# Sparse expert phase: the token-block transpose moves from the tensor engine to quadrant DMAs plus a vector-engine 32x32 transpose, with the expert weights reordered to match

A Trainium2 kernel in raw Bass, reviewed for correctness before it was run.

## The reference

~~~python
import numpy as np
import jax
import jax.numpy as jnp
def _softmax(x, axis=-1):
    return jax.nn.softmax(x, axis=axis)
def _gelu(x):
    return jax.nn.gelu(x, approximate=True)
def _silu(x):
    return jax.nn.silu(x)
def _sigmoid(x):
    return jax.nn.sigmoid(x)
def _layernorm(x, axis=-1, eps=1e-05):
    m = jnp.mean(x, axis=axis, keepdims=True)
    v = jnp.var(x, axis=axis, keepdims=True)
    return (x - m) / jnp.sqrt(v + eps)
def _scatter_add(tgt, idx, src, axis=0):
    return tgt.at[idx].add(src)
def _segment_sum(src, seg, n):
    return jax.ops.segment_sum(src, seg, n)
kernel_name = 'mk_decoder_preln_d1_seqx_r4_10c95d'
def setup_inputs(seed: int=0):
    np.random.seed(seed)
    _w = jnp.asarray
    def _rec_inputs():
        import jax
        import jax.numpy as jnp
        _rk = jax.random.key(seed)
        x = 0.0001212 + 1 * jax.random.normal(jax.random.fold_in(_rk, 1), (16, 128, 512), jnp.float32)
        _lenS = 128 - jax.random.randint(jax.random.fold_in(_rk, 7), (16,), 0, max(1, 128 // 4) + 1, jnp.int32)
        _lenS2 = 128 - jax.random.randint(jax.random.fold_in(_rk, 8), (16,), 0, max(1, 128 // 4) + 1, jnp.int32)
        _ctx_2048P = jax.random.normal(jax.random.fold_in(_rk, 11), (16, 16, 512), jnp.float32)
        _ctx_2048c = jax.random.dirichlet(jax.random.fold_in(_rk, 511), 0.3 * jnp.ones((16,), jnp.float32), (16, 128))
        _ctx_2048t = jnp.einsum('bsk,bkd->bsd', _ctx_2048c, _ctx_2048P)
        _ctx_2048t = _ctx_2048t * jax.lax.rsqrt(jnp.mean(jnp.square(_ctx_2048t)) + 1e-12) * 0.953939
        ctx_2048 = 0.000173663 + 1.0001 * (_ctx_2048t + 0.3 * jax.random.normal(jax.random.fold_in(_rk, 611), (16, 128, 512), jnp.float32))
        return (x, ctx_2048)
    x, ctx_2048 = _rec_inputs()
    def _L0_attn_setup():
        import jax, jax.numpy as jnp
        import numpy as np
        B, T, D_MODEL = (2, 512, 512)
        N_HEADS, D_HEAD = (16, 128)
        MAX_SEQ_LEN = 512
        LOGIT_SOFTCAP = 50.0
        EPS = 1e-06
        def precompute_rope(dim, max_seq_len, theta=10000.0):
            freqs = 1.0 / theta ** (np.arange(0, dim, 2, dtype=np.float32) / dim)
            t = np.arange(max_seq_len, dtype=np.float32)
            angles = np.outer(t, freqs)
            return (jnp.asarray(np.cos(angles)), jnp.asarray(np.sin(angles)))
        def rmsnorm(x, w):
            return x * jax.lax.rsqrt(jnp.mean(x * x, axis=-1, keepdims=True) + EPS) * w
        def apply_rope(x, cos, sin):
            n = x.shape[1]
            x1, x2 = (x[..., ::2], x[..., 1::2])
            c = cos[:n][None, :, None, :]
            s = sin[:n][None, :, None, :]
            out = jnp.stack([x1 * c - x2 * s, x1 * s + x2 * c], axis=-1)
            return out.reshape(x.shape)
        key = jax.random.key(seed)
        ks = jax.random.split(key, 6)
        x = jax.random.normal(ks[0], (B, T, D_MODEL), dtype=jnp.float32)
        wq = 0.02 * jax.random.normal(ks[1], (N_HEADS * D_HEAD, D_MODEL), dtype=jnp.float32)
        wk = 0.02 * jax.random.normal(ks[2], (N_HEADS * D_HEAD, D_MODEL), dtype=jnp.float32)
        wv = 0.02 * jax.random.normal(ks[3], (N_HEADS * D_HEAD, D_MODEL), dtype=jnp.float32)
        wo = 0.02 * jax.random.normal(ks[4], (D_MODEL, N_HEADS * D_HEAD), dtype=jnp.float32)
        q_norm_w = jnp.ones((D_HEAD,), dtype=jnp.float32)
        k_norm_w = jnp.ones((D_HEAD,), dtype=jnp.float32)
        rope_cos, rope_sin = precompute_rope(D_HEAD, MAX_SEQ_LEN)
        return {'x': x, 'wq': wq, 'wk': wk, 'wv': wv, 'wo': wo, 'q_norm_w': q_norm_w, 'k_norm_w': k_norm_w, 'rope_cos': rope_cos, 'rope_sin': rope_sin}
    _L0_attn_all = _L0_attn_setup()
    _L0_attn_in = {k: v for k, v in _L0_attn_all.items() if k in ('wq', 'wk', 'wv', 'wo', 'q_norm_w', 'k_norm_w', 'rope_cos', 'rope_sin')}
    del _L0_attn_all
    def _L0_xattn_setup():
        import jax, jax.numpy as jnp
        import numpy as np
        B_DIM, T_DIM, C_DIM = (16, 256, 512)
        def _wkv(w, u, k, v):
            Bn, Tn, Cn = k.shape
            NEG_INF = jnp.float32(-1e+38)
            def step(carry, kv_t):
                p, q, o = carry
                kt, vt = kv_t
                no = jnp.maximum(o, u + kt)
                A = jnp.exp(o - no)
                E = jnp.exp(u + kt - no)
                y = (A * p + E * vt) / (A * q + E)
                no2 = jnp.maximum(w + o, kt)
                A2 = jnp.exp(w + o - no2)
                E2 = jnp.exp(kt - no2)
                return ((A2 * p + E2 * vt, A2 * q + E2, no2), y)
            init = (jnp.zeros((Bn, Cn), k.dtype), jnp.zeros((Bn, Cn), k.dtype), jnp.full((Bn, Cn), NEG_INF, k.dtype))
            kT = jnp.moveaxis(k, 1, 0)
            vT = jnp.moveaxis(v, 1, 0)
            _, yT = jax.lax.scan(step, init, (kT, vT))
            return jnp.moveaxis(yT, 0, 1)
        key = jax.random.key(seed)
        k1, k2, k3, k4 = jax.random.split(key, 4)
        w = -jnp.exp(jax.random.normal(k1, (C_DIM,), jnp.float32))
        u = jax.random.normal(k2, (C_DIM,), jnp.float32)
        k = jax.random.normal(k3, (B_DIM, T_DIM, C_DIM), jnp.float32)
        v = jax.random.normal(k4, (B_DIM, T_DIM, C_DIM), jnp.float32)
        return {'B': B_DIM, 'T': T_DIM, 'C': C_DIM, 'w': w, 'u': u, 'k': k, 'v': v}
    _L0_xattn_all = _L0_xattn_setup()
    _L0_xattn_in = {k: v for k, v in _L0_xattn_all.items() if k in ('w', 'u')}
    del _L0_xattn_all
    def _L0_ffn_setup():
        import jax, jax.numpy as jnp
        import numpy as np
        H, I, E, TOP_K = (512, 352, 16, 6)
        IS = 704
        NORM_TOPK_PROB = False
        def _silu_and_mul(gate_up):
            d = gate_up.shape[-1] // 2
            g, u = (gate_up[..., :d], gate_up[..., d:])
            return jax.nn.silu(g) * u
        key = jax.random.key(seed)
        ks = jax.random.split(key, 6)
        s = 0.02
        return {'x': jax.random.normal(ks[0], (1, 512, H), jnp.float32), 'gate_w': jax.random.normal(ks[1], (E, H), jnp.float32) * s, 'w1': jax.random.normal(ks[2], (E, 2 * I, H), jnp.float32) * s, 'w2': jax.random.normal(ks[3], (E, H, I), jnp.float32) * s, 'shared_w1': jax.random.normal(ks[4], (2 * IS, H), jnp.float32) * s, 'shared_w2': jax.random.normal(ks[5], (H, IS), jnp.float32) * s}
    _L0_ffn_all = _L0_ffn_setup()
    _L0_ffn_in = {k: v for k, v in _L0_ffn_all.items() if k in ('gate_w', 'w1', 'w2', 'shared_w1', 'shared_w2')}
    del _L0_ffn_all
    return {'x': x, 'ctx_2048': ctx_2048, 'L0_attn_wq': _L0_attn_in['wq'], 'L0_attn_wk': _L0_attn_in['wk'], 'L0_attn_wv': _L0_attn_in['wv'], 'L0_attn_wo': _L0_attn_in['wo'], 'L0_attn_q_norm_w': _L0_attn_in['q_norm_w'], 'L0_attn_k_norm_w': _L0_attn_in['k_norm_w'], 'L0_attn_rope_cos': _L0_attn_in['rope_cos'], 'L0_attn_rope_sin': _L0_attn_in['rope_sin'], 'L0_xattn_w': _L0_xattn_in['w'], 'L0_xattn_u': _L0_xattn_in['u'], 'L0_ffn_gate_w': _L0_ffn_in['gate_w'], 'L0_ffn_w1': _L0_ffn_in['w1'], 'L0_ffn_w2': _L0_ffn_in['w2'], 'L0_ffn_shared_w1': _L0_ffn_in['shared_w1'], 'L0_ffn_shared_w2': _L0_ffn_in['shared_w2']}
def reference(x, ctx_2048, L0_attn_wq, L0_attn_wk, L0_attn_wv, L0_attn_wo, L0_attn_q_norm_w, L0_attn_k_norm_w, L0_attn_rope_cos, L0_attn_rope_sin, L0_xattn_w, L0_xattn_u, L0_ffn_gate_w, L0_ffn_w1, L0_ffn_w2, L0_ffn_shared_w1, L0_ffn_shared_w2):
    import jax
    import jax.numpy as jnp
    def _L0_attn_ref(x, wq, wk, wv, wo, q_norm_w, k_norm_w, rope_cos, rope_sin):
        import jax, jax.numpy as jnp
        import numpy as np
        B, T, D_MODEL = (2, 512, 512)
        N_HEADS, D_HEAD = (16, 128)
        MAX_SEQ_LEN = 512
        LOGIT_SOFTCAP = 50.0
        EPS = 1e-06
        def precompute_rope(dim, max_seq_len, theta=10000.0):
            freqs = 1.0 / theta ** (np.arange(0, dim, 2, dtype=np.float32) / dim)
            t = np.arange(max_seq_len, dtype=np.float32)
            angles = np.outer(t, freqs)
            return (jnp.asarray(np.cos(angles)), jnp.asarray(np.sin(angles)))
        def rmsnorm(x, w):
            return x * jax.lax.rsqrt(jnp.mean(x * x, axis=-1, keepdims=True) + EPS) * w
        def apply_rope(x, cos, sin):
            n = x.shape[1]
            x1, x2 = (x[..., ::2], x[..., 1::2])
            c = cos[:n][None, :, None, :]
            s = sin[:n][None, :, None, :]
            out = jnp.stack([x1 * c - x2 * s, x1 * s + x2 * c], axis=-1)
            return out.reshape(x.shape)
        Bx, Tx, _ = x.shape
        scale = D_HEAD ** (-0.5)
        q = (x @ wq.T).reshape(Bx, Tx, N_HEADS, D_HEAD).transpose(0, 2, 1, 3)
        k = (x @ wk.T).reshape(Bx, Tx, N_HEADS, D_HEAD).transpose(0, 2, 1, 3)
        v = (x @ wv.T).reshape(Bx, Tx, N_HEADS, D_HEAD).transpose(0, 2, 1, 3)
        q = rmsnorm(q, q_norm_w)
        k = rmsnorm(k, k_norm_w)
        q = apply_rope(q, rope_cos, rope_sin)
        k = apply_rope(k, rope_cos, rope_sin)
        scores = jnp.einsum('bhtd,bhsd->bhts', q, k) * scale
        scores = LOGIT_SOFTCAP * jnp.tanh(scores / LOGIT_SOFTCAP)
        mask = jnp.triu(jnp.ones((Tx, Tx), dtype=bool), k=1)
        scores = jnp.where(mask[None, None], -jnp.inf, scores)
        attn = jax.nn.softmax(scores, axis=-1)
        out = jnp.einsum('bhts,bhsd->bhtd', attn, v)
        out = out.transpose(0, 2, 1, 3).reshape(Bx, Tx, N_HEADS * D_HEAD)
        return out @ wo.T
    def _L0_xattn_ref(B, T, C, w, u, k, v):
        import jax, jax.numpy as jnp
        import numpy as np
        B_DIM, T_DIM, C_DIM = (16, 256, 512)
        def _wkv(w, u, k, v):
            Bn, Tn, Cn = k.shape
            NEG_INF = jnp.float32(-1e+38)
            def step(carry, kv_t):
                p, q, o = carry
                kt, vt = kv_t
                no = jnp.maximum(o, u + kt)
                A = jnp.exp(o - no)
                E = jnp.exp(u + kt - no)
                y = (A * p + E * vt) / (A * q + E)
                no2 = jnp.maximum(w + o, kt)
                A2 = jnp.exp(w + o - no2)
                E2 = jnp.exp(kt - no2)
                return ((A2 * p + E2 * vt, A2 * q + E2, no2), y)
            init = (jnp.zeros((Bn, Cn), k.dtype), jnp.zeros((Bn, Cn), k.dtype), jnp.full((Bn, Cn), NEG_INF, k.dtype))
            kT = jnp.moveaxis(k, 1, 0)
            vT = jnp.moveaxis(v, 1, 0)
            _, yT = jax.lax.scan(step, init, (kT, vT))
            return jnp.moveaxis(yT, 0, 1)
        return _wkv(w, u, k, v)
    def _L0_ffn_ref(x, gate_w, w1, w2, shared_w1, shared_w2):
        import jax, jax.numpy as jnp
        import numpy as np
        H, I, E, TOP_K = (512, 352, 16, 6)
        IS = 704
        NORM_TOPK_PROB = False
        def _silu_and_mul(gate_up):
            d = gate_up.shape[-1] // 2
            g, u = (gate_up[..., :d], gate_up[..., d:])
            return jax.nn.silu(g) * u
        B, S, Hd = x.shape
        xf = x.reshape(-1, Hd)
        T = xf.shape[0]
        shared_out = _silu_and_mul(xf @ shared_w1.T) @ shared_w2.T
        logits = xf @ gate_w.T
        probs = jax.nn.softmax(logits.astype(jnp.float32), axis=-1)
        routing_weights, selected = jax.lax.top_k(probs, TOP_K)
        if NORM_TOPK_PROB:
            routing_weights = routing_weights / routing_weights.sum(-1, keepdims=True)
        combine = jnp.zeros((T, E), jnp.float32).at[jnp.arange(T)[:, None], selected].add(routing_weights).astype(x.dtype)
        gate_up = jnp.einsum('th,eoh->teo', xf, w1)
        act = _silu_and_mul(gate_up)
        moe_out = jnp.einsum('te,tei,ehi->th', combine, act, w2)
        return (moe_out + shared_out).reshape(B, S, Hd)
    x = x + _L0_attn_ref(_layernorm(x, axis=-1), L0_attn_wq, L0_attn_wk, L0_attn_wv, L0_attn_wo, L0_attn_q_norm_w, L0_attn_k_norm_w, L0_attn_rope_cos, L0_attn_rope_sin)
    x = x + _L0_xattn_ref(16, 128, 512, L0_xattn_w, L0_xattn_u, _layernorm(x, axis=-1), ctx_2048)
    x = x + _L0_ffn_ref(_layernorm(x, axis=-1), L0_ffn_gate_w, L0_ffn_w1, L0_ffn_w2, L0_ffn_shared_w1, L0_ffn_shared_w2)
    return x
_drawn_inputs = setup_inputs
def setup_inputs(seed=0):
    import zlib
    import numpy as np
    out = dict(_drawn_inputs(seed))
    spreads = {'L0_attn_q_norm_w': (1.0, 0.6), 'L0_attn_k_norm_w': (1.0, 0.6)}
    factors = {'L0_ffn_gate_w': 8.0,
     'L0_ffn_w1': 7.157,
     'L0_ffn_w2': 7.185,
     'L0_ffn_shared_w1': 8.0,
     'L0_ffn_shared_w2': 8.0}
    for name, (base, spread) in spreads.items():
        noise = np.random.default_rng([zlib.crc32(name.encode()), seed]).standard_normal(out[name].shape)
        drawn = base * np.exp(spread * noise) if base else spread * noise
        out[name] = jnp.asarray(drawn.astype(out[name].dtype))
    for name, factor in factors.items():
        out[name] = (out[name] * factor).astype(out[name].dtype)
    return out
~~~

## The kernel before

This version passed the check below.

Parts that the change does not touch are left out, as marked.

~~~python
from contextlib import ExitStack
import concourse.bass as bass
from concourse import mybir
F32 = mybir.dt.float32
F32R = mybir.dt.float32r
I32 = mybir.dt.int32
ACT = mybir.ActivationFunctionType
ALU = mybir.AluOpType
AX = mybir.AxisListType
P = 128
B, T, D = 16, 128, 512
NH, DH = 16, 128
E, TOPK, I = 16, 6, 352
NE = E + 2
KC = D // P
HG = 2
NG = NH // HG
HB = B // 2
IP = 384
IC = IP // P
NQ = B // 2
NBLK = (B * T * TOPK + E * (P - 1)) // P
NTAB = NBLK + 1
DW = D + E
NSH = (NE - E) * B
CW = 2 * I + E
WCOLS = KC * CW + IC * D
PIECE = WCOLS // HB
QK_COLS, V_COLS = KC * 512, KC * 256
W2_AT = KC * CW
NFOLD = 12
NSTEP_B = NG * B
LN_EPS, RMS_EPS = 1e-5, 1e-6
SCALE, CAP = DH ** -0.5, 50.0
NEG = -1e38
TERMS = ((0, 0), (0, 1), (1, 0))
def wait(eng, sem, count):
    if not isinstance(count, int) or count > 0:
        eng.wait_ge(sem, count)
def build(nc, x, ctxT, weights, qw, kw, cos, sin, wkv_w, wkv_u, gateT, out):
    xT_att = nc.dram_tensor("xT_att", (B, P, 2 * D), F32, kind="Internal").ap()
    xT_ffn = nc.dram_tensor("xT_ffn", (B, P, 2 * D), F32, kind="Internal").ap()
    w_split = nc.dram_tensor("w_split", (NG, 2, P, WCOLS), F32, kind="Internal").ap()
    xg = nc.dram_tensor("xg", (NBLK * P, DW), F32, kind="Internal").ap()
    xn_rows = nc.dram_tensor("xn_rows", (10, P, D), F32, kind="Internal").ap()
    yg = nc.dram_tensor("yg", (NBLK * P, D), F32, kind="Internal").ap()
    with ExitStack() as ctx:
        def sb(name, shape, dt=F32):
            return ctx.enter_context(nc.sbuf_tensor(name, shape, dt))
        def sem(name):
            return ctx.enter_context(nc.semaphore(name))
        xres = sb("xres", [P, B, D])
        w_hl = [sb("w_hi", [P, 2, WCOLS], F32R), sb("w_lo", [P, 2, WCOLS], F32R)]
        raw = sb("raw", [P, 2, PIECE])
        xT = sb("xT", [P, 2, 2, D], F32R)
        ident = sb("ident", [P, P])
        expo = sb("expo", [P, 4])
        st6 = sb("st6", [P, 2, 2, 6])
        mv = sb("mv", [P, 2, 2, 2])
        rstd = sb("rstd", [P, 2, 2])
# ... lines 61 to 68 left out
        def seg(name):
            return sb(name, [P, KC * 2, T + 1])
        kS, oS, a2, e2, e2v, pS, qS, wrst = (seg(n) for n in ("kS", "oS", "a2", "e2", "e2v", "pS", "qS", "wrst"))
        dE, aA, vS = (sb(n, [P, KC * 2, T]) for n in ("dE", "aA", "vS"))
        wcol = sb("wcol", [P, KC])
        ucol, nucol = sb("ucol", [P, KC]), sb("nucol", [P, KC])
        gate = sb("gate", [P, KC, E])
        gate_hl = sb("gate_hl", [P, KC, 2, E], F32R)
        early = ctx.enter_context(ExitStack())
        def sb_early(name, shape, dt=F32):
            return early.enter_context(nc.sbuf_tensor(name, shape, dt))
        xn = sb_early("xn", [P, 2, DW])
        qkT = sb_early("qkT", [P, 512])
        vE = sb_early("vE", [P, 4, HG, 130])
# ... lines 83 to 87 left out
        th, ex, on = (sb_early(n, [P, 256])[:, :] for n in ("th", "ex", "on"))
        blank = sb_early("blank", [P, DW])[:, :]
        def flat(t):
            return t[:, :, :].rearrange("p a b -> p (a b)")
        cos_in, sin_in = flat(kS)[:, 0:NH * DH // 2], flat(oS)[:, 0:NH * DH // 2]
        qw_in, kw_in = flat(dE)[:, 0:DH], flat(aA)[:, 0:DH]
        bank = [ctx.enter_context(nc.psum_tensor(f"bank{i}", [P, 512], F32)) for i in range(8)]
# ... lines 95 to 115 left out
        def ln_norm(act, k, b, slot, to):
            act.wait_ge(nm_done, k + 1)
            for j in range(2):
                act.activation(to[:, j, 0:D], xres[:, b + j, :], ACT.Identity, bias=nmean[:, slot, j:j + 1],
                               scale=rstd[:, slot, j:j + 1]).then_inc(ln_done, 1)
        def transposes(pe, out, src, done):
            for c in range(KC):
                last = pe.transpose(out[:, c * P:(c + 1) * P], src(c), ident[:, :])
            last.then_inc(done, 1)
        def piece_act(act, even, par, gpar, at):
            act.wait_ge(piece_in[par], 8 * even + 16 - 8 * NSIDE)
# ... lines 127 to 134 left out
        trA, hiA, loA, stA, tabs = sem("trA"), sem("hiA"), sem("loA"), [sem("stA0"), sem("stA1")], sem("tabs")
        flat_tile = lambda t: t.rearrange("p h n -> p (h n)").bitcast(F32)
        READY = 4
        NSIDE = 6
# ... lines 139 to 145 left out
        S_, VO_, Y_, R_, O_, QT_ = bank[2:8]
        V_, OT_ = VO_[:, 0:256], VO_[:, 256:512]
        heads = lambda ap: ap.rearrange("p (h n) -> p h n", h=HG)
        early.close()
        xnB = sb("xnB", [P, B, DW])
        lg = pr = xnB[:, :, D:DW]
        tg, hid = sb("tg", [P, I])[:, :], sb("hid", [P, IP])[:, :]
        a1 = tg
# ... lines 154 to 195 left out
        scattered = [sem(f"scattered{i}") for i in range(4)]
        x_in, y_st = [sem("x_in0"), sem("x_in1")], [sem("y_st0"), sem("y_st1")]
        trS, xs_hi, xs_lo, y_out = sem("trS"), sem("xs_hi"), sem("xs_lo"), sem("y_out")
        g_in = [sem(f"g_in{b}") for b in range(B)]
        rounds = sem("rounds")
# ... lines 201 to 203 left out
        counts = R_
        xin = [flat(qS)[:, 0:DW], flat(pS)[:, 0:DW]]
        ysb = [flat(a2)[:, 0:D], flat(e2)[:, 0:D]]
        GATE, UP, HT_, YS, YF, TX_ = bank[0:2], bank[2:4], bank[4], bank[6:8], bank[5:7], bank[7]
        SHARED_AT = NG * HB
        NZERO = NBLK
        FIRST_AT = SHARED_AT + 2 * HB
        SPLIT = NSTEP_B // 2
        side = [flat(t)[:, 0:PIECE] for t in (a2, e2, e2v, pS, qS, vS)]
        first_src = [raw[:, 0, :], raw[:, 1, :]] + side
        side_in = ring_in + fT_in
        first_at_ = lambda n: slice(n * PIECE, (n + 1) * PIECE)
        xT_first = [xT[:, 0], xT[:, 1], stage[:, 0], stage[:, 1]]
        bank_first = [bank[2], bank[4], bank[6], bank[7]]
        PITCH = 11
        NLATE = 5
        cj = lambda t, j: t[:, :, :].rearrange("p (c j) t -> p j c t", j=2)[:, j, :, :]
        lnf = lambda j: e2v[:, KC * j:KC * (j + 1), 1:T + 1]
        y_of = lambda c, j: pS[:, 2 * c + j, 0:T]
        def pieces_of(s):
            if not isinstance(s, int) or s < SPLIT - HB:
# ... lines 225 to 242 left out
        def rec_pe(pe, w, at):
# ... lines 244 to 246 left out
            if at == "end" and r == 1 and front:
# ... lines 248 to 250 left out
                wait(pe, res_done, 2 * q - 2)
                transposes(pe, R_, lambda c: lnf(0)[:, c, :], trK)
            if at == "mid" and r == 2 and front:
                pe.wait_ge(ln_done, 2 * call_front(q) + 2)
                pe.wait_ge(kT_in, 2 * q + 1)
                transposes(pe, R_, lambda c: lnf(1)[:, c, :], trK)
            if at == "end" and r == 2 and far and 2 * (k - 1) >= NFOLD:
                pe.wait_ge(kT_in, 2 * min(q, NQ - 1) + 2)
                pe.wait_ge(hiW, 2 * k)
                pe.wait_ge(loW, 2 * k)
                for j in range(2):
                    at = 2 * j * E
                    for c in range(KC):
                        pe.matmul(R_[:, at:at + 2 * E], stage[:, j, 0, c * P:(c + 1) * P],
                                  gate_hl[:, c, :, :].rearrange("p a e -> p (a e)"), start=c == 0, stop=False)
                    for c in range(KC):
                        last = pe.matmul(R_[:, at:at + E], stage[:, j, 1, c * P:(c + 1) * P], gate_hl[:, c, 0, :],
                                         start=False, stop=c == KC - 1)
                    last.then_inc(lg_done, 1)
            if at == "mid" and r == 3 and back:
                pe.wait_ge(y_done, k + 1)
                pe.wait_ge(kT_in, 2 * min(q, NQ - 1) + 2)
                wait(pe, lg_in, k - NFOLD // 2)
                transposes(pe, R_, lambda c: y_of(c, 0), trY)
            if at == "mid" and r == 4 and back:
                pe.wait_ge(res_done, 2 * k + 1)
                transposes(pe, R_, lambda c: y_of(c, 1), trY)
            if at == "mid" and r == 8 and back:
                pe.wait_ge(res_done, 2 * k + 2)
                pe.wait_ge(ln_done, 2 * call_back(k) + 1)
                transposes(pe, R_, lambda c: rows_of(k)[:, 0, c * P:(c + 1) * P], trX)
            if at == "mid" and r == 10 and back:
                pe.wait_ge(ln_done, 2 * call_back(k) + 2)
                pe.wait_ge(loW, 2 * k + 1)
                transposes(pe, R_, lambda c: rows_of(k)[:, 1, c * P:(c + 1) * P], trX)
        def rec_act(act, w, at):
            p, r = w // PITCH, w % PITCH
            q, k = p, p - 1
            front, back, far = 0 <= p < NQ, 0 <= k < NQ, 0 <= k - 1 < NQ
            def norm(call, b, slot, j, out, src):
                act.wait_ge(nm_done, call + 1)
                act.activation(out, src(xres[:, b + j, :]), ACT.Identity, bias=nmean[:, slot, j:j + 1],
                               scale=rstd[:, slot, j:j + 1]).then_inc(ln_done, 1)
            by_chunk = lambda row: row.rearrange("p (c t) -> p c t", c=KC)
            if r == 0 and front:
                j = 0 if at == "first" else 1
# ... lines 297 to 301 left out
            if at == "first" and r in (7, 8) and back:
                j = r - 7
                if j == 0:
                    if k < NLATE:
                        wait(act, rows_st, 16 * k)
                    else:
                        act.wait_ge(acc_done, NSTEP_B)
                        act.wait_ge(xg_zero, 32 * NZERO)
                norm(call_back(k), 2 * k, 1, j, rows_of(k)[:, j, 0:D], lambda row: row)
            if (r, at) in ((9, "first"), (10, "second")) and back:
                j = r - 9
# ... lines 313 to 332 left out
            if r in (6, 7):
# ... lines 334 to 338 left out
                act.activation(aA[:, seg_c, :], dE[:, seg_c, :], ACT.Relu, bias=ucol[:, c:c + 1]).then_inc(amin, 1)
                act.wait_ge(amin, KC * q + c + 1)
                act.activation(dE[:, seg_c, :], dE[:, seg_c, :], ACT.Relu, scale=-1.0,
                               bias=nucol[:, c:c + 1]).then_inc(emin, 1)
            if at == "first" and r == 8:
                act.activation(aA[:, :, :], aA[:, :, :], ACT.Exp, scale=-1.0).then_inc(aA_done, 1)
            if at == "second" and r == 8:
                act.wait_ge(emin, KC * q + KC)
                act.activation(dE[:, :, :], dE[:, :, :], ACT.Exp, scale=-1.0).then_inc(dE_done, 1)
            if at == "second" and r == 9:
# ... lines 349 to 395 left out
        def rec_dve(dve, w):
# ... lines 397 to 411 left out
            if r == 5 and front:
                dve.wait_ge(a2_done, KC * q + KC)
                dve.wait_ge(e2_done, q + 1)
                dve.tensor_tensor_scan(flat(qS), flat(a2), flat(e2), 0.0, ALU.mult, ALU.add).then_inc(qscan, 1)
# ... lines 416 to 478 left out
        def behind(s, fw, b, n):
            if isinstance(s, int):
                return place_of(s - n)[:2]
            return (fw, b - n) if b >= n else (1 - fw, b - n + HB)
        def first(pe, par, fw, half, out, done, cols=I):
            n = 0
            for c in range(KC):
                for a, w in TERMS:
# ... lines 487 to 489 left out
                    n += 1
            last.then_inc(done, 1)
        def second(pe, bw, out):
            n = 0
# ... lines 494 to 641 left out
        NAB = 12
# ... lines 643 to 656 left out
        ROUNDS_BY = 3 * B + 9
        ROUTE_AT = 20
        COUNT_AT = 22
        with nc.Block() as block:
            @block.sync
            def _(sp):
# ... lines 663 to 686 left out
                def step(s, at4, fw, b, g):
# ... lines 688 to 705 left out
                    if not isinstance(s, int) or s < SPLIT:
                        if isinstance(s, int) and s == 0:
                            sp.wait_ge(consts, 6)
                            sp.wait_ge(piece_lo, 1)
                        at = bass.ds(b * PIECE, PIECE)
                        wait(sp, split_st, 32 * s)
                        for h in range(2):
                            sp.dma_start(w_split[bass.ds(g, 1), h, :, at].rearrange("o p c -> (o p) c"),
                                         w_hl[h][:, fw, at].bitcast(F32)).then_inc(split_st, 16)
                    if B <= s < B + NZERO:
                        sp.dma_start(xg[bass.ds((s - B) * P, P), :], blank).then_inc(xg_zero, 16)
                        sp.dma_start(yg[bass.ds((s - B) * P, P), :], blank[:, 0:D]).then_inc(xg_zero, 16)
                    if isinstance(s, int) and s >= SPLIT - 4:
                        i = s - SPLIT
# ... lines 720 to 794 left out
            def _(pe):
                pe.wait_ge(consts, 3)
                for n in range(READY):
                    pe.wait_ge(ln_done, n + 1)
                    transposes(pe, bank_first[n], lambda c: xn[:, n % 2, c * P:(c + 1) * P], trA)
                def ahead_of(s):
                    if s < NSTEP_B + 2:
# ... lines 802 to 810 left out
                def step(s, at4, fw, b, g):
# ... lines 812 to 815 left out
                    if front:
# ... lines 817 to 831 left out
                        n = 0
                        for c in range(KC):
                            for a, w in TERMS:
                                last = pe.matmul(bank[par][:, :], xT[:, par, a, c * P:(c + 1) * P],
# ... lines 836 to 843 left out
                    if mid:
                        pe.wait_ge(k_out, s)
                        pe.wait_ge(rot_done, 2 * s)
                        transposes(pe, QT_, lambda c: rot[:, c * P:(c + 1) * P], t_done)
                    if front:
                        if isinstance(s, int) and s == 0:
# ... lines 850 to 853 left out
                        n = 0
                        for c in range(KC):
                            for a, w in TERMS:
                                at = QK_COLS + c * 256
# ... lines 858 to 899 left out
                    if row_tile(s) is not None:
# ... lines 901 to 903 left out
                        wait(pe, loA, n)
                        transposes(pe, R_, lambda c: xn[:, n % 2, c * P:(c + 1) * P], trA)
                    if rec:
                        rec_pe(pe, s - SPLIT, "end")
# ... lines 908 to 934 left out
                    if t == COUNT_AT:
                        pe.wait_ge(lg_in, NQ - NFOLD // 2)
                        pe.wait_ge(selg_done, 1)
                        pe.wait_ge(tables, 3)
                        pe.matmul(counts[:, 0:B * E], tri, flat(eq), start=True, stop=True)
                        pe.matmul(counts[:, B * E:2 * B * E], ones, flat(eq), start=True, stop=True)\
                            .then_inc(sums_done, 1)
                    if t == COUNT_AT + 3:
                        block_rows(pe)
                    if front:
                        if t > 1:
                            first(pe, par, fw, 1, UP[par], u_done)
                            hook(slots[1])
                        if t == 0:
                            hook(slots[1])
                    if back:
                        pe.wait_ge(hT_hi, t)
                        pe.wait_ge(hT_lo, t)
                        if t == 1:
                            pe.wait_ge(acc_done, NSTEP_B)
                            pe.wait_ge(piece_hi, SHARED_AT + HB)
                            pe.wait_ge(piece_lo, SHARED_AT + HB)
                        wait(pe, added, t - 2)
                        second(pe, shared_of(t - 1)[0], YS[1 - par])
                    if t == 1:
                        hook(slots[1])
                shared(pe, shared_step)
                def transposed(par, done):
                    transposes(pe, TX_, lambda c: xin[par][:, c * P:(c + 1) * P], done)
                def first_at(par, at, half_, out_, done):
                    n = 0
                    for c in range(KC):
                        for a, w in TERMS:
                            last = pe.matmul(out_[:, 0:I], xT[:, par, a, c * P:(c + 1) * P],
                                             flat(w_hl[w])[:, bass.ds(at + (c * CW + half_ * (I + E)), I)],
                                             start=n == 0, stop=n == 11)
                            n += 1
                    last.then_inc(done, 1)
                def second_at(at, out_):
                    n = 0
                    for c in range(IC):
                        for a, w in TERMS:
                            last = pe.matmul(out_[:, :], hT[:, a, c * P:(c + 1) * P],
                                             flat(w_hl[w])[:, bass.ds(at + (W2_AT + c * D), D)],
                                             start=n == 0, stop=n == 3 * IC - 1)
                            n += 1
                    last.then_inc(yF_done, 1)
                def block_step(i, par, front, nxt, load, back, last_at=None):
                    at = None
                    if front:
                        at = pe.value_load(w_at[0:1, bass.ds(i, 1)], min_val=0, max_val=WCOLS)
                        pe.wait_ge(xs_hi, i + 1)
                        pe.wait_ge(xs_lo, i + 1)
                        first_at(par, at, 0, GATE[par], g_done)
                    if back:
                        pe.wait_ge(hid_done, NSH + i)
                        hidden_transposes(pe, HT_)
                    if nxt:
                        pe.wait_ge(x_in[1 - par], 8 * (i + 1 - (1 - par)) + 16)
                        transposed(1 - par, trS)
                    if front:
                        first_at(par, at, 1, UP[par], u_done)
                    if back:
                        if last_at is None:
                            last_at = pe.value_load(w_at[0:1, bass.ds(i - 1, 1)], min_val=0, max_val=WCOLS)
                        pe.wait_ge(hT_hi, NSH + i)
                        pe.wait_ge(hT_lo, NSH + i)
                        second_at(last_at, YF[1 - par])
                    return at
                pe.wait_ge(table_out, 5)
                pe.wait_ge(added, NSH)
                pe.wait_ge(x_in[0], 16)
                transposed(0, trS)
                block_step(0, 0, True, True, True, False)
                with pe.Fori(1, NBLK - 3, 2) as i:
                    at = block_step(i, 1, True, True, True, True)
                    block_step(pe.snap(i + 1), 0, True, True, True, True, at)
                at = block_step(NBLK - 2, 1, True, True, False, True)
                at = block_step(NBLK - 1, 0, True, False, False, True, at)
                block_step(NBLK, 1, False, False, False, True, at)
            @block.scalar
            def _(act):
                def first_piece(n):
                    if n < 2:
                        act.wait_ge(piece_in[n], 16)
                    else:
                        act.wait_ge(side_in[n - 2], 16)
                    act.activation(w_hl[0][:, 0, first_at_(n)], first_src[n], ACT.Copy).then_inc(piece_hi, 1)
                def norm_row(n, slot):
                    act.wait_ge(nm_done, n // 2 + 1)
                    wait(act, trA, n - 1)
                    act.activation(xn[:, n % 2, 0:D], xres[:, n, :], ACT.Identity,
                                   bias=nmean[:, slot, n % 2:n % 2 + 1], scale=rstd[:, slot, n % 2:n % 2 + 1])\
                        .then_inc(ln_done, 1)
                def row_hi(n, out, src):
                    act.wait_ge(trA, n + 1)
                    act.activation(out[:, 0, :], src[:, :], ACT.Copy).then_inc(hiA, 1)
                first_piece(0)
                first_piece(1)
                norm_row(0, 0)
# ... lines 1035 to 1045 left out
                def step(s, at4, fw, b, g):
# ... lines 1047 to 1055 left out
                    if front:
                        act.activation(rot[:, 256:512], bank[par][:, 256:512], ACT.Copy).then_inc(k_out, 1)
                        for n in pieces_of(s) if s > 0 else ():
                            piece_act(act, n - n % 2, n % 2, (n // HB) % 2, bass.ds(n % HB * PIECE, PIECE))
                    if front:
                        act.wait_ge(v_done, s + 1)
# ... lines 1062 to 1069 left out
                    for n in pieces_of(s) if s == 0 else ():
                        piece_act(act, n - n % 2, n % 2, (n // HB) % 2, bass.ds(n % HB * PIECE, PIECE))
                    if rec:
                        rec_act(act, s - SPLIT, "first")
# ... lines 1074 to 1095 left out
                def shared_step(t, par, front, back):
                    slots = rec_slots(t) if front else [None] * 2
                    if t == 0:
# ... lines 1099 to 1101 left out
                        for n in (SHARED_AT + HB - 2, SHARED_AT + HB - 1):
                            piece_act(act, n - n % 2, n % 2, (n // HB) % 2, bass.ds(n % HB * PIECE, PIECE))
                        act.wait_ge(ht_done, 1)
                        hidden_hi(act, HT_)
                    hook(slots[0])
                    if t > 1:
                        act.wait_ge(ht_done, t)
                        hidden_hi(act, HT_)
                    if front and t > 0:
                        act.wait_ge(g_done, t + 1)
                        act.wait_ge(hid_done, t)
                        gate_out(act, GATE[par])
                    hook(slots[1])
                    if front and 0 < t <= 4:
                        for n in (SHARED_AT + HB - 2 + 2 * t, SHARED_AT + HB - 1 + 2 * t):
                            if n < SHARED_AT + 2 * HB:
                                piece_act(act, n - n % 2, n % 2, (n // HB) % 2, bass.ds(n % HB * PIECE, PIECE))
                    if front and t >= NSH - 4:
                        if t == NSH - 4:
                            act.wait_ge(yF_done, NSH - 4)
                        for n in (FIRST_AT + 2 * (t - (NSH - 4)), FIRST_AT + 2 * (t - (NSH - 4)) + 1):
                            piece_act(act, n - n % 2, n % 2, 0, bass.ds(n % HB * PIECE, PIECE))
                    if t == ROUTE_AT:
                        act.wait_ge(lgs_done, 1)
                        act.activation(pr[:, :, :], lg[:, :, :], ACT.Exp).then_inc(ex16, 1)
                shared(act, shared_step)
                def rounds_for(i):
                    return act.value_load(r_need[0:1, bass.ds(i, 1)], min_val=1, max_val=TOPK)
                def load(i, par, rounds_):
                    act.wait_ge(rounds, rounds_)
                    act.dma_start(xin[par], xg[bass.ds(i * P, P), :]).then_inc(x_in[par], 16)
                def weights_for(i):
                    return act.value_load(w_need[0:1, bass.ds(i, 1)], min_val=HB, max_val=E * HB)
                def split_hi(i, par, need):
                    act.wait_ge(w_ready, need)
                    act.activation(xT[:, par, 0, :], TX_[:, :], ACT.Copy).then_inc(xs_hi, 1)
                    col = act.value_load(w_col[0:1, bass.ds(i, 1)], min_val=D, max_val=DW - 1)
                    act.activation(cc[:, par:par + 1], xin[par][:, bass.ds(col, 1)], ACT.Copy, scale=0.5)\
                        .then_inc(cc_done, 1)
                def block_step(i, par, front, nxt, two, three, back):
                    if two:
                        rounds_ = rounds_for(i + 2)
                    if nxt:
                        need = weights_for(i + 1)
                    if back:
                        act.wait_ge(ht_done, NSH + i)
                        hidden_hi(act, HT_)
                    if front:
                        act.wait_ge(g_done, NSH + i + 1)
                        act.wait_ge(hid_done, NSH + i)
                        gate_out(act, GATE[par])
                    if two:
                        act.wait_ge(trS, i + 1)
                        act.wait_ge(cc_done, i + 1)
                        load(i + 2, par, rounds_)
                    if nxt:
                        act.wait_ge(trS, i + 2)
                        split_hi(i + 1, 1 - par, need)
                    if three:
                        act.wait_ge(cc_done, i + 2)
                        load(i + 3, 1 - par, TOPK)
                    if back:
                        act.wait_ge(yF_done, NSH + i)
                        if not (isinstance(i, int) and i < 3):
                            act.wait_ge(y_st[1 - par], 8 * (i - 1 - (1 - par)))
                        act.activation(ysb[1 - par], YF[1 - par][:, :], ACT.Copy).then_inc(y_out, 1)
                        act.wait_ge(y_out, i)
                        act.dma_start(yg[bass.ds((i - 1) * P, P), :], ysb[1 - par]).then_inc(y_st[1 - par], 16)
                act.wait_ge(table_out, 5)
                act.wait_ge(u_done, NSH)
                for par in range(2):
                    load(par, par, rounds_for(par))
                act.wait_ge(trS, 1)
                split_hi(0, 0, weights_for(0))
                block_step(0, 0, True, True, True, False, False)
                with act.Fori(1, ROUNDS_BY, 2) as i:
                    block_step(i, 1, True, True, True, False, True)
                    block_step(act.snap(i + 1), 0, True, True, True, False, True)
                act.wait_ge(trS, ROUNDS_BY + 1)
                act.wait_ge(cc_done, ROUNDS_BY + 1)
                load(ROUNDS_BY + 2, 1, TOPK)
# ... lines 1183 to 1191 left out
            def _(pool):
# ... lines 1193 to 1216 left out
                def step(s, at4, fw, b, g):
                    par = at4 % 2
                    front, mid, back, tail, rec = wants(s)
                    if front:
# ... lines 1221 to 1225 left out
                        for n in pieces_of(s):
                            if isinstance(n, int):
                                piece_pool(pool, n, n % 2, (n // HB) % 2, bass.ds(n % HB * PIECE, PIECE))
                            else:
                                piece_pool(pool, n, par, 1 - fw, bass.ds(b * PIECE, PIECE))
                    if rec:
                        rec_pool(pool, s - SPLIT)
# ... lines 1233 to 1241 left out
                def shared_step(t, par, front, back):
                    if t == 0:
                        for n in (SHARED_AT + HB - 2, SHARED_AT + HB - 1):
                            piece_pool(pool, n, n % 2, (n // HB) % 2, bass.ds(n % HB * PIECE, PIECE))
                    for slot in rec_slots(t) if front else []:
                        if slot is not None:
                            rec_pool(pool, slot)
                            rec_pool_norm(pool, slot)
                    if front and 0 < t <= 4:
                        for n in (SHARED_AT + HB - 2 + 2 * t, SHARED_AT + HB - 1 + 2 * t):
                            if n < SHARED_AT + 2 * HB:
                                piece_pool(pool, n, n % 2, (n // HB) % 2, bass.ds(n % HB * PIECE, PIECE))
                shared(pool, shared_step)
                pool.memset(flat(runT), 1.0).then_inc(zeroed, 1)
# ... lines 1256 to 1268 left out
                def scatter(k):
                    pool.wait_ge(picked, k + 1)
                    for b in range(B):
                        n = k * B + b
                        wait(pool, scattered[n % 4], 16 * (n // 4))
                        pool.indirect_dma_start(out=xg[:, :], out_offset=bass.IndirectOffsetOnAxis(
                            ap=slot_i[:, k, b:b + 1], axis=0), in_=xnB[:, b, :], in_offset=None)\
                            .then_inc(scattered[n % 4], 16)
# ... lines 1277 to 1287 left out
                def gather_add(k):
# ... lines 1289 to 1295 left out
                    for b in range(B):
                        wait(pool, g_in[b], 16 * k)
                        pool.indirect_dma_start(out=xres[:, b, :], out_offset=None, in_=yg[:, :],
                                                in_offset=bass.IndirectOffsetOnAxis(ap=slot_i[:, k, b:b + 1], axis=0),
                                                compute_op=ALU.add).then_inc(g_in[b], 16)
                for e in range(1, E):
# ... lines 1302 to 1321 left out
            def _(dve):
# ... lines 1323 to 1388 left out
                def step(s, at4, fw, b, g):
# ... lines 1390 to 1407 left out
                    if front:
# ... lines 1409 to 1412 left out
                        for h in range(HG):
                            dve.scalar_tensor_tensor(out=rot[:, h * DH:(h + 1) * DH],
                                                     in0=bank[par][:, h * DH:(h + 1) * DH], scalar=rr[:, h:h + 1],
                                                     in1=rope[:, bass.ds(g * (2 * P) + h * DH, DH)], op0=ALU.mult,
                                                     op1=ALU.mult).then_inc(rot_done, 1)
                    if row_tile(s - 1) is not None:
# ... lines 1419 to 1472 left out
                        block_bases(dve)
                        pick_round(dve, 0)
                        pick_round(dve, 1)
                    if t == COUNT_AT + 2:
                        block_columns(dve)
                        pick_round(dve, 2)
                    if t == COUNT_AT + 3:
                        block_table(dve)
                        pick_round(dve, 3)
                        pick_round(dve, 4)
                    if t == COUNT_AT + 4:
                        pick_round(dve, 5)
                    if back:
                        dve.wait_ge(yF_done, t)
                        add_up(dve, shared_of(t - 1)[1], YS[1 - par])
                    if front and t >= NSH - 4:
                        for n in (FIRST_AT + 2 * (t - (NSH - 4)), FIRST_AT + 2 * (t - (NSH - 4)) + 1):
                            at = slice(n % HB * PIECE, (n % HB + 1) * PIECE)
                            dve.wait_ge(piece_hi, n + 1)
                            dve.tensor_tensor(w_hl[1][:, 0, at], raw[:, n % 2, :], w_hl[0][:, 0, at].bitcast(F32),
                                              ALU.subtract).then_inc(w_ready, 1)
                dve.memset(hid[:, I:IP], 0.0).then_inc(tabs, 1)
                dve.wait_ge(tabs, 23)
                shared(dve, shared_step)
                def split_lo(par):
                    dve.tensor_tensor(xT[:, par, 1, :], TX_[:, :], xT[:, par, 0, :].bitcast(F32),
                                      ALU.subtract).then_inc(xs_lo, 1)
                def block_step(i, par, front, nxt, load_, back):
                    if back:
                        dve.wait_ge(hT_hi, NSH + i)
                        hidden_lo(dve, HT_)
                    if nxt:
                        dve.wait_ge(xs_hi, i + 2)
                        split_lo(1 - par)
                    if front:
                        dve.wait_ge(tg_done, NSH + i + 1)
                        gated(dve, GATE[par])
                        dve.wait_ge(u_done, NSH + i + 1)
                        dve.wait_ge(a1_done, NSH + i + 1)
                        dve.wait_ge(ht_done, NSH + i)
                        dve.wait_ge(cc_done, i + 1)
                        hidden(dve, i, UP[par], cc[:, par:par + 1])
                dve.wait_ge(xs_hi, 1)
                split_lo(0)
                sparse(dve, block_step)
def kernel(**inputs):
    import numpy as np
    import concourse.bacc as bacc
    from concourse.bass_utils import run_bass_kernel_spmd
    a = {k: np.asarray(v) for k, v in inputs.items()}
    nc = bacc.Bacc("TRN2", target_bir_lowering=False, num_devices=1)
    def chunks(m):
        return m.reshape(-1, P, m.shape[1]).transpose(1, 0, 2).reshape(P, -1)
    groups = []
    for g in range(NG):
        r = slice(g * HG * DH, (g + 1) * HG * DH)
        qk = np.concatenate([a["L0_attn_wq"][r].T, a["L0_attn_wk"][r].T], axis=1)
        used = [chunks(qk), chunks(a["L0_attn_wv"][r].T), chunks(a["L0_attn_wo"][:, r].T)]
        pad = WCOLS - sum(u.shape[1] for u in used)
        groups.append(np.concatenate(used + [np.zeros((P, pad), np.float32)], axis=1))
    ups, downs = [], []
    sw1, sw2 = a["L0_ffn_shared_w1"], a["L0_ffn_shared_w2"]
    for h in range(2):
        ups.append(np.concatenate([sw1[h * I:(h + 1) * I], sw1[(2 + h) * I:(3 + h) * I]], axis=0))
        downs.append(sw2[:, h * I:(h + 1) * I])
    ups += [a["L0_ffn_w1"][e] for e in range(E)]
    downs += [a["L0_ffn_w2"][e] for e in range(E)]
    for up, down in zip(ups, downs):
        w2 = np.concatenate([down.T, np.zeros((IP - I, D), np.float32)], axis=0)
        logits = a["L0_ffn_gate_w"] if len(groups) == NG else np.zeros((E, D), np.float32)
        cols = np.concatenate([up[:I], logits, up[I:]], axis=0)
        groups.append(np.concatenate([chunks(cols.T), chunks(w2)], axis=1))
    weights = np.stack(groups).reshape(len(groups), P, HB, PIECE).transpose(0, 2, 1, 3).reshape(-1, P, PIECE)
    arrays = {
        "x": a["x"],
        "ctxT": a["ctx_2048"].reshape(NQ, 2, T, KC, P).transpose(0, 4, 3, 1, 2).reshape(NQ, P, KC * 2 * T),
        "weights": weights,
        "qw": a["L0_attn_q_norm_w"],
        "kw": a["L0_attn_k_norm_w"],
        "cos": a["L0_attn_rope_cos"][:NH].reshape(-1),
        "sin": a["L0_attn_rope_sin"][:NH].reshape(-1),
        "wkv_w": a["L0_xattn_w"].reshape(KC, P).T,
        "wkv_u": a["L0_xattn_u"].reshape(KC, P).T,
        "gateT": chunks(a["L0_ffn_gate_w"].T),
    }
    feed, args = {}, []
    for name, v in arrays.items():
        v = np.ascontiguousarray(v)
        feed[f"in_{name}"] = v
        args.append(nc.dram_tensor(f"in_{name}", v.shape, mybir.dt.from_np(v.dtype), kind="ExternalInput").ap())
    args.append(nc.dram_tensor("out_x", (B, T, D), F32, kind="ExternalOutput").ap())
    build(nc, *args)
    r = run_bass_kernel_spmd(nc, [feed], core_ids=[0])
    return r.results[0]["out_x"]
~~~

## The change

The change takes the four 128x128 transposes per routed block off the tensor engine. Four DMAs per load place each 128-feature slab in its own 32-partition quadrant, and a fifth brings the routing columns. One vector-engine 32x32 block transpose then writes the transposed block into `TX_`. The resulting feature order is absorbed on the host by permuting the columns of `L0_ffn_w1` with `by_quad`, and `x_in` is counted in units of five DMAs per load.

~~~diff
--- before.py
+++ after.py
@@ -29,8 +29,11 @@
 QK_COLS, V_COLS = KC * 512, KC * 256
 W2_AT = KC * CW
 NFOLD = 12
 NSTEP_B = NG * B
+QUAD = 32
+NQUAD = P // QUAD
+LOADS = NQUAD + 1
 LN_EPS, RMS_EPS = 1e-5, 1e-6
 SCALE, CAP = DH ** -0.5, 50.0
 NEG = -1e38
 TERMS = ((0, 0), (0, 1), (1, 0))
@@ -958,10 +961,8 @@
                         second(pe, shared_of(t - 1)[0], YS[1 - par])
                     if t == 1:
                         hook(slots[1])
                 shared(pe, shared_step)
-                def transposed(par, done):
-                    transposes(pe, TX_, lambda c: xin[par][:, c * P:(c + 1) * P], done)
                 def first_at(par, at, half_, out_, done):
                     n = 0
                     for c in range(KC):
                         for a, w in TERMS:
@@ -988,11 +989,8 @@
                         first_at(par, at, 0, GATE[par], g_done)
                     if back:
                         pe.wait_ge(hid_done, NSH + i)
                         hidden_transposes(pe, HT_)
-                    if nxt:
-                        pe.wait_ge(x_in[1 - par], 8 * (i + 1 - (1 - par)) + 16)
-                        transposed(1 - par, trS)
                     if front:
                         first_at(par, at, 1, UP[par], u_done)
                     if back:
                         if last_at is None:
@@ -1002,10 +1000,8 @@
                         second_at(last_at, YF[1 - par])
                     return at
                 pe.wait_ge(table_out, 5)
                 pe.wait_ge(added, NSH)
-                pe.wait_ge(x_in[0], 16)
-                transposed(0, trS)
                 block_step(0, 0, True, True, True, False)
                 with pe.Fori(1, NBLK - 3, 2) as i:
                     at = block_step(i, 1, True, True, True, True)
                     block_step(pe.snap(i + 1), 0, True, True, True, True, at)
@@ -1128,14 +1124,20 @@
                 def rounds_for(i):
                     return act.value_load(r_need[0:1, bass.ds(i, 1)], min_val=1, max_val=TOPK)
                 def load(i, par, rounds_):
                     act.wait_ge(rounds, rounds_)
-                    act.dma_start(xin[par], xg[bass.ds(i * P, P), :]).then_inc(x_in[par], 16)
+                    rows = xg[bass.ds(i * P, P), :]
+                    for a in range(NQUAD):
+                        act.dma_start(xin[par][a * QUAD:(a + 1) * QUAD, 0:D].rearrange("t (q c) -> t q c", q=NQUAD),
+                                      rows[:, a * P:(a + 1) * P].rearrange("(q t) c -> t q c", q=NQUAD))\
+                            .then_inc(x_in[par], 16)
+                    act.dma_start(xin[par][:, D:DW], rows[:, D:DW]).then_inc(x_in[par], 16)
                 def weights_for(i):
                     return act.value_load(w_need[0:1, bass.ds(i, 1)], min_val=HB, max_val=E * HB)
                 def split_hi(i, par, need):
                     act.wait_ge(w_ready, need)
                     act.activation(xT[:, par, 0, :], TX_[:, :], ACT.Copy).then_inc(xs_hi, 1)
+                    act.wait_ge(x_in[par], LOADS * 8 * (i - par) + LOADS * 16)
                     col = act.value_load(w_col[0:1, bass.ds(i, 1)], min_val=D, max_val=DW - 1)
                     act.activation(cc[:, par:par + 1], xin[par][:, bass.ds(col, 1)], ACT.Copy, scale=0.5)\
                         .then_inc(cc_done, 1)
                 def block_step(i, par, front, nxt, two, three, back):
@@ -1496,13 +1498,19 @@
                 shared(dve, shared_step)
                 def split_lo(par):
                     dve.tensor_tensor(xT[:, par, 1, :], TX_[:, :], xT[:, par, 0, :].bitcast(F32),
                                       ALU.subtract).then_inc(xs_lo, 1)
+                def turn(i, par):
+                    dve.wait_ge(x_in[par], LOADS * 8 * (i - par) + LOADS * 16)
+                    dve.transpose(TX_[:, :], xin[par][:, 0:D].rearrange("p (q k c) -> p k q c", q=NQUAD, k=KC))\
+                        .then_inc(trS, 1)
                 def block_step(i, par, front, nxt, load_, back):
                     if back:
                         dve.wait_ge(hT_hi, NSH + i)
                         hidden_lo(dve, HT_)
                     if nxt:
+                        dve.wait_ge(xs_lo, i + 1)
+                        turn(i + 1, 1 - par)
                         dve.wait_ge(xs_hi, i + 2)
                         split_lo(1 - par)
                     if front:
                         dve.wait_ge(tg_done, NSH + i + 1)
@@ -1511,8 +1519,9 @@
                         dve.wait_ge(a1_done, NSH + i + 1)
                         dve.wait_ge(ht_done, NSH + i)
                         dve.wait_ge(cc_done, i + 1)
                         hidden(dve, i, UP[par], cc[:, par:par + 1])
+                turn(0, 0)
                 dve.wait_ge(xs_hi, 1)
                 split_lo(0)
                 sparse(dve, block_step)
 def kernel(**inputs):
@@ -1534,9 +1543,10 @@
     sw1, sw2 = a["L0_ffn_shared_w1"], a["L0_ffn_shared_w2"]
     for h in range(2):
         ups.append(np.concatenate([sw1[h * I:(h + 1) * I], sw1[(2 + h) * I:(3 + h) * I]], axis=0))
         downs.append(sw2[:, h * I:(h + 1) * I])
-    ups += [a["L0_ffn_w1"][e] for e in range(E)]
+    by_quad = np.arange(D).reshape(NQUAD, KC, QUAD).transpose(1, 0, 2).reshape(-1)
+    ups += [a["L0_ffn_w1"][e][:, by_quad] for e in range(E)]
     downs += [a["L0_ffn_w2"][e] for e in range(E)]
     for up, down in zip(ups, downs):
         w2 = np.concatenate([down.T, np.zeros((IP - I, D), np.float32)], axis=0)
         logits = a["L0_ffn_gate_w"] if len(groups) == NG else np.zeros((E, D), np.float32)
~~~

## The check

The check is the build for the chip, then a run in the instruction-level simulator with its race detector on. The run must end, and the outputs must be finite and agree with the reference within bounds. The ways it can end:

A. it passes
B. a data race: two accesses to the same memory (SBUF, PSUM or DRAM) that nothing orders, a PSUM bank conflict among them
C. a semaphore race: a wait that different increments can meet, or an increment or clear that is not ordered with a wait and can change what the wait sees
D. deadlock or hang: instructions wait on each other for ever, whether the build finds the cycle, the simulator stops, or the run times out
E. NaN or inf turns up in an output or on the way
F. wrong values: finite, but they differ from the reference by more than the check allows
G. a read of memory that was never written or still holds another tile's data, or an access out of bounds
H. the build refuses the kernel: no space, an operand or instruction that the hardware rules do not allow, or a check of the builder such as low-precision accumulation
I. the chip stops the program with an error

## The review, before the run

**Layout.** The DMAs give `xin[32a+t, 128q+c] = rows[32q+t, 128a+c]`. The view `p k q c` followed by a blockwise transpose gives `TX_[32a+c, 128k+32q+t] = rows[32q+t, 128a+32k+c]`. `by_quad` maps position 128k+32a+c to feature 128a+32k+c, which is the same order. Only the routed experts' `w1` is permuted. Shared weights, gate and `w2` stay as they were. The values are right.

**Coverage.** Four quadrants times 512 columns plus `D:DW` fill all of `xin[par]`. There is no unwritten read.

**Counts on `x_in`.** Each load adds 5*16 = 80. The wait is 40*(i-par)+80, so 80 for the first load of a parity, 160 for the next, and 4480 for block 110. `load(i + 2, par)` follows `wait_ge(trS, i + 1)` and `cc_done` i+1. No later increment can therefore meet an earlier wait, and `xin` is not overwritten while it is read. The `three` path also follows `trS` i+2 and `cc_done` i+2.

**`xT` reuse.** `trS` no longer comes from PE. ACT still waits `g_done` NSH+i+1 before `split_hi(i + 1)`, and that gate product follows both halves of block i-1 on PE. For block 0, `u_done` NSH covers it. Safe.

**Deadlock.** `turn(i + 1)` needs a load that ACT issued at least one step earlier. ACT's wait on `trS` i+2 comes after `hidden_hi`, which DVE needs first. The chain closes without a cycle.

**`TX_` inside the loop.** ACT's read of block i is covered by `xs_hi`. DVE's own read in `split_lo(i)` is covered by the new `dve.wait_ge(xs_lo, i + 1)`. `split_lo(i + 1)` reads the new data after `xs_hi` i+2, which follows `trS`. Safe.

**`TX_` at entry: least trust.** `YS, YF, TX_ = bank[6:8], bank[5:7], bank[7]`, so `TX_` is `YS[1]`. NSH is 32. The last shared step, t = 32, has par 0, and its `add_up(dve, ..., YS[1 - par])` reads bank 7.

The old code had `pe.wait_ge(added, NSH)` before the first transpose into bank 7. That wait remains on PE, but the writer is now DVE. `turn(0, 0)` waits only for `x_in[0]` >= 80.

Those loads follow `table_out`, `u_done` NSH and `rounds`. `u_done` NSH is a PE event of t = 31, and nothing shown makes the other two depend on `added` 32. PE's `wait(pe, added, t - 2)` followed by DVE's `yF_done` proves only `added` 30.

So the last read of bank 7 and the first transpose into it have only DVE program order between them.

This kernel does not treat program order as enough for a read followed by a write on one engine. ACT waits on `amin` between reading `dE` into `aA` and rewriting `dE`, and the new `xs_lo` wait serves the same purpose on `TX_`. The Trainium skill's Vector engine page says the pipeline DRAIN is not a visibility fence on one engine, although its measurements are of reads after writes. A detector that orders accesses by semaphores reports `add_up` against `turn(0, 0)` on bank 7. A `dve.wait_ge(added, NSH)` before `turn(0, 0)` would close it.

**Bank conflicts.** PE writes banks 0 to 6 in the sparse phase, so it does not touch bank 7 there. PE's last write there is ordered by `yF_done` 32.

**Instruction legality.** The transpose is fp32 to fp32, from SBUF to PSUM, with three free input dims against a flat output. The Trainium skill's PSUM page allows 4-byte vector writes. A builder shape check is the residual doubt.

**Numerics.** A transpose only moves data, and the hi/lo split is unchanged.

Chances: A 0.33, B 0.50, C 0.03, D 0.03, E 0.01, F 0.03, G 0.01, H 0.05, I 0.01.

Forecast: B.

## The result

The version failed with a data race.

~~~text
RaceCondition: Single-core race (core 0)
WRITE(bank7) without proper synchronization with prior op READ(bank7) which is DVE instruction #1530, but this WRITE is only synchronized with DVE instructions through #1529.
Prior Instruction I-21031 : DVE TensorTensor wait:S[yF_done]>=32 out=[dt.float32@xres_set+7680:[[8192, 128], [1, 512]]] in=[dt.float32@xres_set+7680:[[8192, 128], [1, 512]], dt.float32@bank7_set:[[512, 128], [1, 512]]] op=AluOpType.add  update:S[added]++1
Current Instruction I-21033 : DVE StreamTranspose wait:S[x_in0]>=80 out=[dt.float32@bank7_set:[[512, 128], [1, 512]]] in=[dt.float32@qS_set:[[1032, 128], [32, 4], [128, 4], [1, 32]]]  update:S[trS]++1
~~~

## The repair

A later version passed the same check. Against the failing version:

~~~diff
--- before.py
+++ after.py
@@ -1514,18 +1514,19 @@
                         split_lo(1 - par)
                     if front:
                         dve.wait_ge(tg_done, NSH + i + 1)
                         gated(dve, GATE[par])
                         dve.wait_ge(u_done, NSH + i + 1)
                         dve.wait_ge(a1_done, NSH + i + 1)
                         dve.wait_ge(ht_done, NSH + i)
                         dve.wait_ge(cc_done, i + 1)
                         hidden(dve, i, UP[par], cc[:, par:par + 1])
+                dve.wait_ge(added, NSH)
                 turn(0, 0)
                 dve.wait_ge(xs_hi, 1)
                 split_lo(0)
                 sparse(dve, block_step)
 def kernel(**inputs):
     import numpy as np
     import concourse.bacc as bacc
     from concourse.bass_utils import run_bass_kernel_spmd
     a = {k: np.asarray(v) for k, v in inputs.items()}
~~~

## Why

The fault is that a write to PSUM bank 7 moved to another engine while the wait protecting it stayed behind.

`YS, YF, TX_ = bank[6:8], bank[5:7], bank[7]` makes `YS[1]` and `TX_` the same bank. NSH is (18 - 16) * 16 = 32. In the shared phase DVE runs `dve.wait_ge(yF_done, t)` and then `add_up(dve, shared_of(t - 1)[1], YS[1 - par])`. The prior instruction in the message waits for `yF_done` >= 32, so it is t = 32. It reads bank 7 and adds into `xres` at offset 7680 = 15 * 512, which is row tile 15. On completion it raises `added`, and this is the 32nd increment.

Before the change, the next write to bank 7 was PE's `transposed(0, trS)`, behind `pe.wait_ge(added, NSH)`. That wait made the write follow the completed read.

After the change the write is `turn(0, 0)` on DVE. Its only wait is `dve.wait_ge(x_in[par], LOADS * 8 * (i - par) + LOADS * 16)`, which is 80 at i = 0, as the message shows. The loads behind that count follow `table_out`, `u_done` at NSH and `rounds`. None of these carried completion of the last `add_up`: the tool found the transpose synchronized with DVE only through #1529, while the read is #1530. Only program order on DVE separates the two, and the checker does not accept that as ordering. `pe.wait_ge(added, NSH)` still stands, but it holds back PE, which does not write bank 7 after that wait any more.

The repair is the single line `dve.wait_ge(added, NSH)` before `turn(0, 0)`. `added` is raised by the reading instruction itself, so the count 32 means that the last read of bank 7 has finished before the transpose starts. This is real ordering, not a way of hiding the report. It cannot block for ever, because all 32 `add_up` calls come earlier in DVE's own program.

Inside the loop the same hazard exists between `split_lo(i)`, which reads `TX_`, and `turn(i + 1)`, which writes it. There the change did add `dve.wait_ge(xs_lo, i + 1)`. The repair leaves it alone and the repaired version passed, so only the entry was missing its wait.

The quadrant DMAs, the `LOADS` counts, the second `x_in` wait in `split_hi`, the four-dimensional input view of the transpose and `by_quad` have nothing to do with the failure. All of them are unchanged in the version that passed, which also shows that the build accepts the transpose and that the permuted feature order gives values within the check's bounds.

The evidence does not show which instruction #1529 is, what I-21032 is, or through which semaphore DVE learned of everything up to #1529.

## On a chip

Nothing shown settles whether bank 7 would be overwritten early on a chip. The Trainium skill's page on VectorE perf modes measures stale data between consecutive instructions of that engine with no semaphore, but for a read after a write; here a write follows a read, and no measurement of that case is given.

## The review in hindsight

The review named the fault, the bank, both instructions and the line that cures it, and its letter was B. The deciding step was to resolve the alias, "`TX_` is `YS[1]`", and then to ask what became of the deleted transpose's guard: "That wait remains on PE, but the writer is now DVE."

It then followed the new wait back through the loads to `table_out`, `u_done` and `rounds`, instead of taking a wait on a DMA semaphore as proof that earlier DVE work had finished. It also used the kernel's own habit as evidence: the `amin` wait on ACT and the new `xs_lo` wait show that same-engine reuse is guarded by semaphores here.

One detail is narrower than the tool's count. The review said that PE's `wait(pe, added, t - 2)` followed by `yF_done` "proves only `added` 30", which holds for that route through `added`. The tool reports synchronization through #1529, one DVE instruction short of the read; the 31st add comes before the 32nd in DVE's program, so that count takes it in as well. The conclusion does not depend on it.

## What to carry to other kernels

When an operation moves from one engine to another, list every wait that stood in front of it on the old engine and check that each order it gave the operation, where the operation needs it, holds again on the new engine. Resolve bank aliases first, because the last reader may use another name from an earlier phase. If the last reader and the new writer end up on the same engine, do not count on program order: between these two DVE instructions the check wanted a semaphore. Check the first use at the entry of a phase apart from the loop body, since a wait inside the loop does not cover it.
